# A change to a kernel

A Trainium2 kernel in raw Bass. Each change is traced through the code before it is run; then its result is given, and at the end why.

## The inputs

From the reference program:

~~~python
kernel_name = 'mk_flamingo_gated_d2_seqx_r8_8e7300'
~~~

The reference program's inputs, by name, type and shape:

~~~text
x: float32 [64, 64, 128]
ctx_1024: float32 [64, 64, 128]
g_xattn: float32 [2]
g_ffn: float32 [2]
L0_xattn_Wq: float32 [128, 128]
L0_xattn_bq: float32 [128]
L0_xattn_Wk: float32 [128, 128]
L0_xattn_bk: float32 [128]
L0_xattn_Wv: float32 [128, 128]
L0_xattn_bv: float32 [128]
L0_xattn_Wff: float32 [128, 128]
L0_xattn_bff: float32 [128]
L0_ffn_W_up: float32 [64, 1024]
L0_ffn_A_up: float32 [64, 64, 32]
L0_ffn_B_up: float32 [64, 64, 32]
L0_ffn_scale_up: float32 [1]
L0_ffn_bias_up: float32 [4096]
L0_ffn_W_down: float32 [64, 4096]
L0_ffn_A_down: float32 [64, 32, 64]
L0_ffn_B_down: float32 [64, 32, 64]
L0_ffn_scale_down: float32 [1]
L0_ffn_bias_down: float32 [1024]
L1_xattn_Wq: float32 [128, 128]
L1_xattn_bq: float32 [128]
L1_xattn_Wk: float32 [128, 128]
L1_xattn_bk: float32 [128]
L1_xattn_Wv: float32 [128, 128]
L1_xattn_bv: float32 [128]
L1_ffn_Wg: float32 [4, 128]
L1_ffn_bg: float32 [4]
L1_ffn_Wi: float32 [512, 128]
L1_ffn_Wo: float32 [128, 512]
L1_ffn_A: float32 [4, 4, 128]
L1_ffn_B: float32 [4, 512, 4]
~~~

## The kernel

This version passes the check below. Parts that the changes do not touch are left out, as marked.

~~~python
from contextlib import ExitStack
import concourse.bass as bass
from concourse import mybir
F32 = mybir.dt.float32
BF16 = mybir.dt.bfloat16
U32 = mybir.dt.uint32
I32 = mybir.dt.int32
ALU = mybir.AluOpType
ACT = mybir.ActivationFunctionType
AX_X = mybir.AxisListType.X
ROWS, D = 4096, 128
TILES = ROWS // 128
CHUNK = 4
W = CHUNK * D
CHUNKS = TILES // CHUNK
EXPERTS = 64
EPS = 1e-5
NEWTON = 3
KEEP_UP, KEEP_UP2, KEEP_DOWN, KEEP_DOWN2 = 40, 16, 16, 16
SCALE = float(D) ** -0.5
HIDDEN, FC = 512, 4
LORA_E, LORA_R = 4, 4
LR = LORA_E * LORA_R
PROJ = LORA_E + LR
def spread(ap, axis, n):
    u = ap.unsqueeze(axis)
    shape = list(u.shape)
    shape[axis] = n
    return u.broadcast_to(shape)
def flamingo_kernel(nc, x_in, ctx_in, consts, gates, rows, cols, attn_w, w_up_router, w_down_router,
                    a_up, b_up, a_down, b_down, bias_up, bias_down, wi_t, wo_t, wg_a, lora_b, out):
    with ExitStack() as ctx:
        def sb(name, n, dt=F32, p=128):
            return ctx.enter_context(nc.sbuf_tensor(name, [p, n], dt))
        def sem(name):
            return ctx.enter_context(nc.semaphore(name))
        banks = ctx.enter_context(nc.psum_tensor("banks", [128, 8, 512], F32))
# ... lines 38 to 54 left out
        ident_b = sb("ident_b", 128, BF16)
        stat = sb("stat", 2 * CHUNK * 6)
        mv = sb("mv", 2 * 2 * CHUNK * 2)
        rstd = sb("rstd", 6 * CHUNK)
        shift = sb("shift", 6 * CHUNK)
        mx = sb("mx", CHUNK)
        newton = sb("newton", 4 * CHUNK)
        negm = sb("negm", 2 * CHUNK)
        rsum = sb("rsum", 2 * CHUNK)
        rinv = sb("rinv", CHUNK)
        v8 = sb("v8", 32)
        ix8 = sb("ix8", 32, U32)
        idx = sb("idx", 8)
# ... lines 68 to 85 left out
        def step_buf(region, at, n, k):
            return region[:, at + (k % n) * W:at + (k % n) * W + W]
        def ctx_ring(L, k):
            return step_buf(region_h, 4096, 4, k) if L == 0 else step_buf(region_t, 2048, 4, k)
        A = region_a
# ... lines 91 to 131 left out
        H = region_h
        f_ln = lambda k: step_buf(H, 0, 2, k)
# ... lines 134 to 160 left out
        l_rest = H[:, T0 + 512:T0 + 640]
        l_parts = H[:, T0 + 640:T0 + 1024].bitcast(BF16)
# ... lines 163 to 176 left out
        m_stats, m_ln, m_lnT_pe, m_lnT, m_xt = (sem("m_stats"), sem("m_ln"), sem("m_lnT_pe"),
                                                sem("m_lnT"), sem("m_xt"))
        ru = {n: sem(f"ru_{n}") for n in "log_pe log lgT_pe gap egap oh oh_pe ohT_a ohT_d prb pb_pe pb".split()}
# ... lines 180 to 193 left out
        ff = {n: sem(f"ff_{n}") for n in fnames}
        stored = sem("stored")
        dve_step, pool_step = sem("dve_step"), sem("pool_step")
        block = ctx.enter_context(nc.Block())
        def here(k):
            return 0 <= k < CHUNKS
        ATT_STEPS = [range(CHUNKS + 5), range(CHUNKS + 3)]
        FF_STEPS = range(CHUNKS + 3)
        UP_CASTS = {8: (0,), 9: (1,), 10: (2,), 11: (3, 4), 12: (5, 6, 7)}
        UP_RESTS = {9: (0,), 10: (1,), 12: (2, 3)}
        ATT1_EARLY = {3: 0, 6: 1}
        FF_EARLY = {8: 0, 9: 1}
        SPLIT = 8
        def split_cast(act, n, raw, hm, lo):
            tb, stage = ((0, 0), (1, 0), (0, 1), (0, 2), (1, 1), (1, 2), (0, 3), (1, 3))[n]
            src = raw[:, tb * 2048:(tb + 1) * 2048]
            if stage == 1:
                act.wait_ge(split_pool, tb + 1)
            if stage == 3:
                act.wait_ge(split_pool, tb + 3)
            dst, part = ((hm[tb], slice(0, 128)), (hm[tb], slice(64, 128)), (lo[tb], slice(0, 64)),
                         (lo[tb], slice(0, 64)))[stage]
            act.activation(dst[part, :], src[part, :], ACT.Copy).then_inc(split_act, 1)
        def split_rest(pool, n, raw, hm, lo):
            tb, part = n % 2, slice(0, 128) if n < 2 else slice(0, 64)
            src = raw[part, tb * 2048:(tb + 1) * 2048]
            pool.wait_ge(split_act, (1, 2, 4, 6)[n])
            pool.tensor_tensor(src, src, (hm if n < 2 else lo)[tb][part, :], ALU.subtract
                               ).then_inc(split_pool, 1)
        def x_blocks(t):
            return (x_bd(t).rearrange("p (n x g i) -> p n x g i", n=4, x=2, g=4),
                    xT[:, t * 128:(t + 1) * 128].rearrange("p (n i) -> p n i", n=4))
        def q_out(L, k, eng):
            S = att[L]
            eng.wait_ge(S["q_pe"], k + 1)
            if k >= 2:
                eng.wait_ge(S["s_pe"], k - 1)
            if L == 0:
                eng.tensor_scalar(qT_s(L, k), banks[:, 3, :], bq[L], None, ALU.add).then_inc(S["q"], 1)
            else:
                eng.activation(qT_s(L, k), banks[:, 3, :], ACT.Identity, bias=bq[L]).then_inc(S["q"], 1)
        def linker(eng, step_sem):
            count = [0]
            def link(ins):
                count[0] += 1
                ins.then_inc(step_sem, 1)
                eng.wait_ge(step_sem, count[0])
            return link
        @block.sync
        def _(sp):
            sp.dma_start(x_res[:, 0:W].rearrange("p (t d) -> p t d", t=CHUNK),
                         x_in[0:CHUNK].rearrange("t p d -> p t d")).then_inc(x_in_sem[0], 16)
            sp.dma_start(const[:, :], consts).then_inc(consts_in, 16)
            sp.dma_start(ctx_ring(0, 0).rearrange("p (t d) -> p t d", t=CHUNK),
                         ctx_in[0:CHUNK].rearrange("t p d -> p t d")).then_inc(ctx_in_sem[0], 16)
            sp.dma_start(w_att[:, :], attn_w).then_inc(weights_in, 16)
            sp.dma_start(gate[:, :], gates.broadcast_to([128, 6])).then_inc(small_in, 16)
            sp.dma_start(row_c[:, :], rows.broadcast_to([128, 260])).then_inc(small_in, 16)
            sp.dma_start(col_c[:, :], cols).then_inc(small_in, 16)
            for k in range(1, CHUNKS):
                for i in range(k, k + 1) if k < 4 else range(4, CHUNKS) if k == 4 else ():
                    sp.dma_start(x_res[:, i * W:(i + 1) * W].rearrange("p (t d) -> p t d", t=CHUNK),
                                 x_in[i * CHUNK:(i + 1) * CHUNK].rearrange("t p d -> p t d")
                                 ).then_inc(x_in_sem[i], 16)
                if k >= 4:
                    sp.wait_ge(att[0]["u_pe"], k - 3)
                sp.dma_start(ctx_ring(0, k).rearrange("p (t d) -> p t d", t=CHUNK),
                             ctx_in[k * CHUNK:(k + 1) * CHUNK].rearrange("t p d -> p t d")
                             ).then_inc(ctx_in_sem[k % 4], 16)
                if k == 2:
                    for tb, table in enumerate((b_up, a_up)):
                        for half in range(2):
                            sp.dma_start(raw_up[64 * half:64 * half + 64, tb * 2048:tb * 2048 + 2048],
                                         table).then_inc(up_raw_in, 16)
                if k == 3:
                    sp.dma_start(wu, w_up_router).then_inc(router_in, 16)
                    for half in range(2):
                        sp.dma_start(bup[64 * half:64 * half + 64, :], bias_up).then_inc(router_in, 16)
                    sp.dma_start(bias_rows[:, :], bias_down).then_inc(router_in, 16)
            sp.wait_ge(g_pe, 32)
            for tb, table in enumerate((a_down, b_down)):
                for half in range(2):
                    sp.dma_start(raw_dn[64 * half:64 * half + 64, tb * 2048:tb * 2048 + 2048],
                                 table).then_inc(down_raw_in, 16)
            sp.wait_ge(s2_pe, TILES // 2)
            for half in range(2):
                sp.dma_start(wd_bd[64 * half:64 * half + 64, :].rearrange("p (j x e) -> p j x e", j=64, x=2)[:, :, half, :],
                             w_down_router).then_inc(wd_in, 16)
            sp.wait_ge(split_act, SPLIT + 6)
            for k in range(CHUNKS):
                if k >= 4:
                    sp.wait_ge(att[1]["u_pe"], k - 3)
                sp.dma_start(ctx_ring(1, k).rearrange("p (t d) -> p t d", t=CHUNK),
                             ctx_in[k * CHUNK:(k + 1) * CHUNK].rearrange("t p d -> p t d")
                             ).then_inc(ctx_in_sem[k % 4], 16)
                if k == 3:
                    sp.wait_ge(d1_pe, TILES)
                    sp.dma_start(wi_s, wi_t).then_inc(lora_in, 16)
                    sp.dma_start(wo_s, wo_t).then_inc(lora_in, 16)
                    sp.dma_start(wga_s, wg_a).then_inc(lora_in, 16)
                    for i in range(6):
                        sp.dma_start(lb_raw[i * LR:(i + 1) * LR, :], lora_b).then_inc(lora_in, 16)
            for k in range(CHUNKS):
                sp.wait_ge(ff["y"], k + 1)
                sp.dma_start(out[k * CHUNK:(k + 1) * CHUNK].rearrange("t p d -> p t d"),
                             x_res[:, k * W:(k + 1) * W].rearrange("p (t d) -> p t d", t=CHUNK)
                             ).then_inc(stored, 16)
            sp.wait_ge(stored, 16 * CHUNKS)
        @block.gpsimd
        def _(pool):
            link = linker(pool, pool_step)
            chains = [0]
            def rstd_chain(ks, home, done, used):
                n = CHUNK * len(ks)
                m = mv[:, 16 * (chains[0] % 2):16 * (chains[0] % 2) + 2 * n].rearrange("p (t c) -> p t c", c=2)
                var, half = newton[:, 0:n], newton[:, 2 * CHUNK:2 * CHUNK + n]
                y = rstd[:, home:home + n]
                chains[0] += 1
                pool.wait_ge(mv_ready, chains[0])
                if used:
                    pool.wait_ge(*used)
                link(pool.tensor_scalar(var, m[:, :, 1], EPS, None, ALU.add))
                link(pool.tensor_scalar(y.bitcast(I32), var.bitcast(I32), -0.5, float(0x5F3759DF),
                                        ALU.mult, ALU.add))
                for i in range(NEWTON):
                    link(pool.tensor_tensor(half, y, y, ALU.mult))
                    link(pool.tensor_tensor(half, half, var, ALU.mult))
                    link(pool.tensor_scalar(half, half, -0.5, 1.5, ALU.mult, ALU.add))
                    link(pool.tensor_tensor(y, half, y, ALU.mult))
                link(pool.tensor_tensor(half, m[:, :, 0], y, ALU.mult))
                link(pool.tensor_scalar(shift[:, home:home + n], half, -1.0, None, ALU.mult))
                pool.nop().then_inc(done, 1)
            def pair_chain(p, S, before):
                used = (S["ln"], 2 * p - 2) if p >= 2 else (before["ln"], 2 * p + 6) if before else None
                rstd_chain((2 * p, 2 * p + 1), 2 * CHUNK * (p % 2), S["stats"], used)
            def lora_factors(n):
                pick = lambda c: sel[:, c:c + 1].broadcast_to([96, HIDDEN])
                if n == 0:
# ... lines 332 to 343 left out
                elif n == 5:
                    link(pool.tensor_tensor(lb_part, lb_part, lb_mid, ALU.add))
                    pool.tensor_tensor(lb_part, lb_part, lb_hi, ALU.add).then_inc(ff["lb"], 1)
                    pool.wait_ge(ff["lb"], 1)
            def attention_step(L, j):
                S, before = att[L], att[0] if L else None
                if L == 0 and j == 0:
                    pair_chain(0, S, before)
                    pool.wait_ge(bias_ready, 2)
                if j % 2 == 0 and here(j + 2) and (L, j) != (1, 0):
                    pair_chain(j // 2 + 1, S, before)
                k = j
                if here(k):
                    pool.wait_ge(S["ln"], k + 1)
                    xk = x_res[:, k * W:(k + 1) * W].rearrange("p (t d) -> p t d", t=CHUNK)
                    pool.tensor_tensor(xk, xk, spread(bias_x[:, L * 128:(L + 1) * 128], 1, CHUNK),
                                       ALU.add).then_inc(S["xb"], 1)
                    pool.wait_ge(S["xb"], k + 1)
                k = j - 3
                if here(k) and L == 0:
                    rstd_chain((k,), CHUNK * (4 + k % 2), m_stats, (m_ln, k - 1) if k >= 2 else None)
                elif L == 1 and j in (6, 7):
                    pair_chain(j - 6, ff, att[1])
                if L == 1 and 3 <= j < 9:
                    lora_factors(j - 3)
                for n in UP_RESTS.get(j, ()) if L == 0 else ():
                    split_rest(pool, n, raw_up, up_hm, up_lo)
                    pool.wait_ge(split_pool, n + 1)
# ... lines 372 to 411 left out
            def ff_step(j):
                k = j - 2
                if here(k):
                    for fc in range(FC):
                        part = slice(fc * W, (fc + 1) * W)
                        pool.wait_ge(ff["h2"], FC * k + fc + 1)
                        pool.wait_ge(ff["h1"], FC * k + fc + 1)
                        if k >= 2 and fc == 0:
                            pool.wait_ge(ff["o_pe"], k - 1)
                        pool.tensor_tensor(h_s(k)[:, part], h1_s[:, part], h2_s[:, part], ALU.add).then_inc(ff["h"], 1)
                if j % 2 == 0 and here(j + 4):
                    pair_chain(j // 2 + 2, ff, att[1])
            for t in range(TILES):
# ... lines 425 to 427 left out
                xt = x_res[:, t * 128:(t + 1) * 128]
                pool.tensor_tensor(xt, xt, y_r(t), ALU.add).then_inc(x2, 1)
                if t - 24 in ATT1_EARLY:
                    attention_step(1, ATT1_EARLY[t - 24])
            for j in ATT_STEPS[1]:
                if j >= len(ATT1_EARLY):
                    attention_step(1, j)
                if j in FF_EARLY:
                    ff_step(FF_EARLY[j])
            for j in FF_STEPS[len(FF_EARLY):]:
                ff_step(j)
        @block.scalar
        def _(act):
            def copy(dst, src):
                return act.activation(dst, src, ACT.Copy)
            act.wait_ge(small_in, 48)
            act.activation(tgate[:, :], gate[:, 0:4], ACT.Tanh).then_inc(gates_ready, 1)
            def normalise(dst, k, pairs, stats_sem, done_sem):
                act.wait_ge(stats_sem, k // 2 + 1 if pairs else k + 1)
                for i in range(CHUNK):
                    j = CHUNK * (k % 4 if pairs else 4 + k % 2) + i
                    ins = act.activation(dst[:, i * D:(i + 1) * D], x_res[:, k * W + i * D:k * W + (i + 1) * D],
                                         ACT.Identity, bias=shift[:, j:j + 1], scale=rstd[:, j:j + 1])
                ins.then_inc(done_sem, 1)
            def attention_step(L, j):
                S = att[L]
                if j == 0:
                    if L == 1:
                        act.wait_ge(db_pe, 32)
                    normalise(ln_s(L, 0), 0, True, S["stats"], S["ln"])
                k = j - 3
                if here(k):
                    act.wait_ge(S["pt_pe"], k + 1)
                    if k >= 2:
                        act.wait_ge(S["u_pe"], k - 1)
                    copy(pT_s(L, k), banks[:, 5, :]).then_inc(S["pt"], 1)
                k = j
                if here(k):
                    act.wait_ge(S["ctxT_pe"], k + 1)
                    if k >= 2:
                        act.wait_ge(S["k_pe"], k - 1)
                    copy(ctxT_s(L, k), banks[:, 0, :]).then_inc(S["ctxT"], 1)
                k = j - 2
                if here(k):
                    act.wait_ge(S["sm"], k + 1)
                    if k >= 2:
                        act.wait_ge(S["pt_pe"], k - 1)
                        act.wait_ge(S["x"], k - 1)
                    for i in range(CHUNK):
                        j2 = (k % 2) * CHUNK + i
                        ins = act.activation(prob_s(L, k)[:, i * D:(i + 1) * D], sm_s(L, k)[:, i * D:(i + 1) * D],
                                             ACT.Exp, bias=negm[:, j2:j2 + 1], scale=SCALE,
                                             accum_out=rsum[:, j2:j2 + 1])
                    ins.then_inc(S["prob"], 1)
                k = j - 1
                if here(k):
                    act.wait_ge(S["k_pe"], k + 1)
                    if k >= 2:
                        act.wait_ge(S["s_pe"], k - 1)
                    act.activation(kT_s(L, k), banks[:, 2, :], ACT.Identity, bias=bk[L]).then_inc(S["k"], 1)
                    if L == 1:
                        q_out(L, k, act)
                k = j - 5
                if L == 0 and here(k):
                    act.wait_ge(m_lnT_pe, k + 1)
                    copy(lnT_all[:, k * W:(k + 1) * W], banks[:, 0, :]).then_inc(m_lnT, 1)
                k = j + 1
                if here(k):
                    if k >= 2:
                        act.wait_ge(S["lnT_pe"], k - 1)
                    normalise(ln_s(L, k), k, True, S["stats"], S["ln"])
                k = j - 4
                if L == 0 and here(k):
                    if k >= 2:
                        act.wait_ge(m_lnT_pe, k - 1)
                        act.wait_ge(m_xt, k - 1)
                    normalise(mln_s(k), k, False, m_stats, m_ln)
                for n in UP_CASTS.get(j, ()) if L == 0 else ():
                    if n == 0:
                        act.wait_ge(up_raw_in, 64)
                    split_cast(act, n, raw_up, up_hm, up_lo)
            for j in ATT_STEPS[0]:
                attention_step(0, j)
            act.wait_ge(ru["log_pe"], 3)
            copy(logT_up.rearrange("p (q t n) -> p t q n", q=4, n=4),
                 banks[0:64, 2, :].rearrange("p (t q n) -> p t q n", q=4, n=4)).then_inc(ru["log"], 1)
            act.wait_ge(ru["gap"], 1)
            act.activation(egap[:, :], gap[:, :], ACT.Exp).then_inc(ru["egap"], 1)
            act.wait_ge(ru["oh_pe"], 1)
            copy(oh_up_T[:, 0:512].rearrange("p (s P x) -> p s x P", s=2, x=2),
                 banks[:, 4, :].rearrange("p (s x P) -> p s x P", s=2, x=2)).then_inc(ru["ohT_a"], 1)
            def x_blocks_out(t):
                if t >= 3:
                    act.wait_ge(s1_pe, t - 2)
                if t == 2:
                    act.wait_ge(tables_up, 2)
                dst, src = x_blocks(t)
                for g in range(3):
                    for x in range(2):
                        q = (g // 2) * 2 + x
                        ins = copy(dst[32 * g:32 * g + 32, :, x, g, :], src[32 * q:32 * q + 32, :, :])
                ins.then_inc(xbd_ready, 1)
# ... lines 530 to 575 left out
                    copy(dst[0:64, 4 * v:4 * v + 4, :, :, 0], src[0:64]).then_inc(da_act, 1)
                for v in range(0, 8, 2):
                    act.wait_ge(db_pe, 8 * k + v + 1)
                    dst = b_nat.rearrange("p (m s o) -> p o s m", m=64, s=2)
                    src = banks[:, v % 4, :].rearrange("p (o s m) -> p o s m", o=4, s=2)
                    copy(dst[:, 4 * v:4 * v + 4, :, :], src).then_inc(db_act, 1)
            def ff_step(j):
                if j == 0:
                    normalise(f_ln(0), 0, True, ff["stats"], ff["ln"])
                k = j
                if here(k):
                    act.wait_ge(ff["lnT_pe"], k + 1)
                    if k >= 3:
                        act.wait_ge(ff["z2_pe"], FC * (k - 2))
                    copy(f_lnT(k), banks[:, 0, :]).then_inc(ff["lnT"], 1)
                k = j - 1
                if here(k):
                    act.wait_ge(ff["exp_in"], k + 1)
                    act.activation(r_exp, r_sh, ACT.Exp).then_inc(ff["exp"], 1)
                k = j + 1
                if here(k):
                    if k >= 2:
                        act.wait_ge(ff["lnT_pe"], k - 1)
                    normalise(f_ln(k), k, True, ff["stats"], ff["ln"])
                k = j - 1
                if here(k):
                    low = l_low.rearrange("p (m c) -> p m c", c=LR)
                    rest = l_rest.rearrange("p (m c) -> p m c", c=LR)
                    parts = l_parts.rearrange("p (m six c) -> p m six c", m=2 * CHUNK, six=6)
                    act.wait_ge(ff["low"], k + 1)
                    if k >= 1:
                        act.wait_ge(ff["lora_pe"], k)
                    copy(parts[:, :, 0, :], low).then_inc(ff["hi"], 1)
                    copy(parts[:, :, 2, :], low)
                    copy(parts[:, :, 4, :], low)
                    act.wait_ge(ff["rest"], 2 * k + 1)
                    copy(parts[:, :, 1, :], rest)
                    copy(parts[:, :, 3, :], rest).then_inc(ff["mid"], 1)
                k = j - 2
                if here(k):
                    for fc in range(FC):
                        act.wait_ge(ff["z1_pe"], FC * k + fc + 1)
                        if k >= 1 and fc == 0:
                            act.wait_ge(ff["h"], FC * k)
                        act.activation(h1_s[:, fc * W:(fc + 1) * W], banks[:, 4 + (FC * k + fc) % 3, :],
                                       ACT.Relu).then_inc(ff["h1"], 1)
                k = j - 1
                if here(k):
                    act.wait_ge(ff["rest"], 2 * k + 2)
                    copy(parts[:, :, 5, :], rest).then_inc(ff["parts"], 1)
                    act.wait_ge(ff["ratio_pe"], k + 1)
                    if k >= 1:
                        act.wait_ge(ff["h2"], FC * k)
                    copy(ratio_T, banks[:, 3, :]).then_inc(ff["ratio"], 1)
                    act.wait_ge(ff["lora_pe"], k + 1)
                    if k >= 2:
                        act.wait_ge(ff["z2_pe"], FC * (k - 1))
                    copy(lora_T(k), banks[0:96, 2, :].bitcast(BF16)).then_inc(ff["lora"], 1)
            for j in ATT_STEPS[1]:
                attention_step(1, j)
                if j in FF_EARLY:
                    ff_step(FF_EARLY[j])
            for j in FF_STEPS[len(FF_EARLY):]:
                ff_step(j)
        @block.vector
        def _(dve):
            link = linker(dve, dve_step)
            handed = [0]
            stats_of = []
            def statistics(ks, done, count):
                n = handed[0]
                handed[0] += 1
                stats_of.append((done, count))
                tiles = [k * CHUNK + i for k in ks for i in range(CHUNK)]
                for i, t in enumerate(tiles):
                    ins = dve.bn_stats(stat[:, 6 * i:6 * i + 6], x_res[:, t * D:(t + 1) * D])
                link(ins)
                if n >= 2:
                    dve.wait_ge(*stats_of[n - 2])
                for i in range(len(tiles)):
                    at = 16 * (n % 2) + 2 * i
                    ins = dve.bn_aggr(mv[:, at:at + 2], stat[:, 6 * i:6 * i + 6])
                ins.then_inc(mv_ready, 1)
                dve.wait_ge(mv_ready, n + 1)
            def stats(L, p):
                for k in (2 * p, 2 * p + 1):
                    if L == 0:
                        dve.wait_ge(x_in_sem[k], 16)
                    else:
                        dve.wait_ge(x2, CHUNK * (k + 1))
                statistics((2 * p, 2 * p + 1), att[L]["stats"], p + 1)
            def attention_step(L, j):
                S = att[L]
                if L == 0 and j == 0:
                    stats(0, 0)
                k = j - 5
                if L == 0 and here(k):
                    dve.wait_ge(m_ln, k + 1)
                    for i in range(CHUNK):
                        t = k * CHUNK + i
                        ins = dve.transpose(
                            xT[:, t * 128:(t + 1) * 128].rearrange("p (n b r) -> p b n r", n=4, b=4),
# ... lines 678 to 722 left out
                if here(k):
# ... lines 724 to 731 left out
                        ins = dve.scalar_tensor_tensor(xt, banks[:, 7, i * D:(i + 1) * D], rinv[:, i:i + 1],
                                                       xt, ALU.mult, ALU.add)
                    ins.then_inc(S["x"], 1)
                    if L == 0:
                        dve.wait_ge(S["x"], k + 1)
                        statistics((k,), m_stats, k + 1)
                    elif j in (6, 7):
                        dve.wait_ge(S["x"], 2 * (j - 6) + 2)
                        statistics((2 * (j - 6), 2 * (j - 6) + 1), ff["stats"], j - 5)
            dve.wait_ge(small_in, 48)
            dve.tensor_copy(vff_tmp[:, 0:128], spread(bv0[:, 0], 1, 128)).then_inc(bv_ready, 1)
            dve.wait_ge(consts_in, 16)
            dve.tensor_copy(ident_b[:, :], ident).then_inc(ident_b_ready, 1)
            for j in ATT_STEPS[0]:
                attention_step(0, j)
# ... lines 747 to 859 left out
                    if k >= 2 and j == 4:
                        stats(1, k - 2)
                    if k == 3 and j in ATT1_EARLY:
                        attention_step(1, ATT1_EARLY[j])
            m16 = lambda ap: ap.rearrange("p (m c) -> p m c", c=LR)
            parts = lambda i: l_parts.rearrange("p (m six c) -> p m six c", m=2 * CHUNK, six=6)[:, :, i, :]
            def ff_step(j):
                k = j - 1
                if here(k):
                    dve.wait_ge(ff["proj_pe"], k + 1)
                    pk = proj(k).rearrange("p (t c) -> p t c", c=PROJ)
                    pp = banks[:, 1, 0:CHUNK * PROJ].rearrange("p (t c) -> p t c", c=PROJ)
                    dve.tensor_tensor(pk[:, :, 0:LORA_E], pp[:, :, 0:LORA_E],
# ... lines 873 to 901 left out
                    if k >= 1:
                        dve.wait_ge(ff["ratio_pe"], k)
                    dve.tensor_reduce(r_ratio, e3(r_pick), AX_X, ALU.add).then_inc(ff["ratio_w"], 1)
                    link(dve.tensor_reduce(r_sum, e3(r_exp), AX_X, ALU.add))
                    link(dve.reciprocal(r_inv, r_sum))
                    link(dve.tensor_scalar(r_w0(k), r_inv, tgate[:, 3:4], None, ALU.mult))
                    dve.wait_ge(ff["hi"], k + 1)
                    dve.tensor_tensor(m16(l_rest), m16(l_low), parts(0), ALU.subtract).then_inc(ff["rest"], 1)
                k = j - 3
                if here(k):
                    dve.wait_ge(ff["o_pe"], k + 1)
                    for i in range(CHUNK):
                        xt = x_res[:, k * W + i * D:k * W + (i + 1) * D]
# ... lines 915 to 918 left out
                if here(k):
                    dve.wait_ge(ff["ratio"], k + 1)
                    for fc in range(FC):
# ... lines 922 to 926 left out
                        if here(k + 1) and fc == 0:
                            dve.wait_ge(ff["mid"], k + 2)
                            dve.tensor_tensor(m16(l_rest), m16(l_rest), parts(1), ALU.subtract
                                              ).then_inc(ff["rest"], 1)
                elif k == -1:
                    dve.wait_ge(ff["mid"], 1)
                    dve.tensor_tensor(m16(l_rest), m16(l_rest), parts(1), ALU.subtract).then_inc(ff["rest"], 1)
                if j % 2 == 0 and here(j + 4):
                    dve.wait_ge(att[1]["x"], j + 6)
                    statistics((j + 4, j + 5), ff["stats"], j // 2 + 3)
            for j in ATT_STEPS[1]:
                if j >= len(ATT1_EARLY):
                    attention_step(1, j)
                if j in FF_EARLY:
                    ff_step(FF_EARLY[j])
            for j in FF_STEPS[len(FF_EARLY):]:
                ff_step(j)
        @block.tensor
        def _(pe):
            def tiles4(fn):
                for i in range(CHUNK):
                    ins = fn(slice(i * D, (i + 1) * D))
                return ins
            def keep_clock(n):
                for i in range(n):
                    pe.matmul(banks[:, 7, 0:128], ident_b[:, :], ident_b[:, :], start=True, stop=True)
            def transpose4(bank, src):
                return tiles4(lambda c: pe.transpose(banks[:, bank, c], src[:, c], ident))
            def router_up(k0, k1):
                if k0 == 0:
                    pe.wait_ge(router_in, 16 * 4)
                    pe.wait_ge(att[0]["k"], CHUNKS)
                pe.wait_ge(m_lnT, k1)
                tok = lnT_all.rearrange("p (n r) -> p n r", r=8)
                n = slice(k0 * 64, k1 * 64)
                for r in range(8):
                    ins = pe.matmul(banks[0:64, 2, n], wu[:, r * 64:(r + 1) * 64], tok[:, n, r],
                                    start=(r == 0), stop=(r == 7))
                ins.then_inc(ru["log_pe"], 1)
            def attention_step(L, j):
                S = att[L]
# ... lines 968 to 1026 left out
                if here(k):
# ... lines 1028 to 1033 left out
                    tiles4(lambda c: pe.matmul(banks[:, 7, c], uT_s(L, k)[:, c], wout[L],
                                               start=True, stop=True)).then_inc(S["o_pe"], 1)
                if L == 0 and j == CHUNKS + 1:
                    router_up(0, 4)
                if L == 0 and j == CHUNKS + 3:
                    router_up(4, 6)
            for j in ATT_STEPS[0]:
                attention_step(0, j)
            router_up(6, 8)
            pe.wait_ge(ru["log"], 1)
            for q in range(4):
                ins = pe.transpose(banks[:, 3, q * 64:(q + 1) * 64], logT_up[:, q * 128:(q + 1) * 128], ident[0:64, 0:64])
            ins.then_inc(ru["lgT_pe"], 1)
            pe.wait_ge(att[0]["x"], CHUNKS)
            pe.wait_ge(ident_b_ready, 1)
            keep_clock(KEEP_UP)
            pe.wait_ge(ru["oh"], 1)
            pe.wait_ge(ident_b_ready, 1)
            oh = oh_up.rearrange("p (k x s e) -> p k x s e", k=2, x=2, s=2)
# ... lines 1053 to 1206 left out
                                                    b_nat[:, at:at + 32],
                                                    u_bd(t)[:, (m * 2 + s) * 64:(m * 2 + s + 1) * 64],
                                                    start=(s == 0), stop=(s == 1))
                        ins.then_inc(d2_pe, 1)
                    if k == 3 and j in ATT1_EARLY:
                        attention_step(1, ATT1_EARLY[j])
            def ff_step(j):
                if j == 0:
                    pe.wait_ge(lora_in, 16 * 9)
                k = j
                if here(k):
                    pe.wait_ge(ff["ln"], k + 1)
                    if k >= 1:
                        pe.wait_ge(ff["lnT"], k)
                    transpose4(0, f_ln(k)).then_inc(ff["lnT_pe"], 1)
                k = j - 3
                if here(k):
# ... lines 1224 to 1237 left out
                    def slot0(fc, k=k, lv=lv):
                        n = FC * k + fc
                        f = slice(fc * 128, (fc + 1) * 128)
                        if n >= 3:
                            pe.wait_ge(ff["h2"], n - 2)
                        pe.matmul(banks[:, 4 + n % 3, :], wi_s[:, f], f_lnT(k), start=True, stop=False)
                        pe.matmul(banks[:, 4 + n % 3, :], lb_part[:, f], lv[:, 0, :], start=False, stop=True,
                                  ).then_inc(ff["z1_pe"], 1)
                    def slot1(fc, k=k, lv=lv):
                        n = FC * k + fc
                        f = slice(fc * 128, (fc + 1) * 128)
                        pe.wait_ge(ff["h1"], n + 1)
                        pe.matmul(banks[:, 4 + n % 3, :], lb_part[:, f], lv[:, 1, :], start=False, stop=True,
                                  skip_group_check=True).then_inc(ff["z2_pe"], 1)
# ... lines 1252 to 1263 left out
                    for i in range(CHUNK):
                        ins = pe.matmul(banks[:, 1, i * PROJ:(i + 1) * PROJ], f_lnT(k)[:, i * D:(i + 1) * D],
                                        wga_s, start=True, stop=True)
                    ins.then_inc(ff["proj_pe"], 1)
                if here(j - 2):
                    slot1(3)
                k = j - 1
                if here(k):
                    pe.wait_ge(ff["ratio_w"], k + 1)
                    if k >= 1:
                        pe.wait_ge(ff["ratio"], k)
                    for i in range(CHUNK):
                        ins = pe.matmul(banks[:, 3, i * D:(i + 1) * D],
                                        r_ratio[:, i:i + 1].broadcast_to([128, 128]), ident, start=True, stop=True)
                    ins.then_inc(ff["ratio_pe"], 1)
                    pe.wait_ge(ff["parts"], k + 1)
                    if k >= 1:
                        pe.wait_ge(ff["lora"], k)
                    lp = l_parts.rearrange("p (m c) -> p m c", m=2 * CHUNK)
                    lb = banks[0:96, 2, :].bitcast(BF16).rearrange("p (m c) -> p m c", m=2 * CHUNK)
                    for m in range(2 * CHUNK):
                        ins = pe.transpose(lb[:, m, :], lp[:, m, :], ident_b[:, :])
                    ins.then_inc(ff["lora_pe"], 1)
            for j in ATT_STEPS[1]:
                if j >= len(ATT1_EARLY):
                    attention_step(1, j)
                if j in FF_EARLY:
                    ff_step(FF_EARLY[j])
            pe.wait_ge(ff["lb"], 1)
            for n in ("s_ev", "pt", "u", "x"):
                pe.wait_ge(att[1][n], CHUNKS)
            for j in FF_STEPS[len(FF_EARLY):]:
                ff_step(j)
def kernel(**inputs):
    import numpy as np
    import concourse.bacc as bacc
    from concourse import mybir as _mybir
    from concourse.bass_utils import run_bass_kernel_spmd
    v = {k: np.asarray(a) for k, a in inputs.items()}
    f32 = np.float32
    r = np.arange(128)
    same = (r[:, None] // 64) == (r[None, :] // 64)
    e4 = np.arange(4)
    consts = np.zeros((128, 472), f32)
    consts[:, 0:128] = np.eye(128, dtype=f32)
    consts[:, 128:256] = np.where(same & (r[None, :] <= r[:, None]), 0.0, -1e30)
    consts[:, 256:384] = np.where(same, 0.0, -1e30)
    consts[:, 384:448] = np.arange(64)
    consts[:, 448:464] = (e4[None, :] < e4[:, None]).reshape(-1)
    consts[:, 464:466] = np.arange(2)
    place = r[:96] // 16
    for c, places in enumerate(((0, 1, 5), (2, 3), (4,))):
        consts[:96, 466 + c] = np.isin(place, places)
    def t(name):
        return v[name].T
    arrays = {
        "x": v["x"].reshape(TILES, 128, D),
        "ctx": v["ctx_1024"].reshape(TILES, 128, D),
        "consts": consts,
        "gates": np.concatenate([v["g_xattn"], v["g_ffn"], v["L0_ffn_scale_up"], v["L0_ffn_scale_down"]])[None, :],
        "rows": np.concatenate([v["L0_xattn_bff"], v["L1_xattn_bv"], v["L1_ffn_bg"]])[None, :],
        "cols": np.stack([v["L0_xattn_bq"], v["L0_xattn_bk"], v["L0_xattn_bv"], v["L1_xattn_bq"],
                          v["L1_xattn_bk"]], axis=1),
        "attn_w": np.concatenate([t("L0_xattn_Wq"), t("L0_xattn_Wk"), t("L0_xattn_Wff"), v["L0_xattn_Wv"],
                                  t("L1_xattn_Wq"), t("L1_xattn_Wk"), t("L1_xattn_Wv")], axis=1),
        "w_up_router": v["L0_ffn_W_up"].reshape(64, 8, 128).transpose(2, 1, 0).reshape(128, 512),
        "w_down_router": v["L0_ffn_W_down"].reshape(64, 64, 64).transpose(1, 2, 0),
        "a_up": v["L0_ffn_A_up"].reshape(64, 64, 8, 4).transpose(0, 1, 3, 2).reshape(64, 2048),
        "b_up": v["L0_ffn_B_up"].reshape(64, 2048),
        "a_down": v["L0_ffn_A_down"].reshape(64, 2048),
        "b_down": v["L0_ffn_B_down"].reshape(64, 2048),
        "bias_up": v["L0_ffn_bias_up"].reshape(64, 64),
        "bias_down": np.tile(v["L0_ffn_bias_down"].reshape(8, 128), (16, 1)),
        "wi_t": t("L1_ffn_Wi"),
        "wo_t": v["L1_ffn_Wo"].T.reshape(FC, 128, D).transpose(1, 0, 2).reshape(128, FC * D),
        "wg_a": np.concatenate([t("L1_ffn_Wg"), v["L1_ffn_A"].reshape(LR, D).T], axis=1),
        "lora_b": v["L1_ffn_B"].transpose(0, 2, 1).reshape(LR, HIDDEN),
    }
    nc = bacc.Bacc("TRN2", target_bir_lowering=False, num_devices=1)
    feed, args = {}, []
    for name, a in arrays.items():
        a = np.ascontiguousarray(a)
        feed[f"in_{name}"] = a
        args.append(nc.dram_tensor(f"in_{name}", a.shape, _mybir.dt.from_np(a.dtype), kind="ExternalInput").ap())
    res = nc.dram_tensor("out_x", (TILES, 128, D), _mybir.dt.float32, kind="ExternalOutput").ap()
    flamingo_kernel(nc, *args, res)
    got = run_bass_kernel_spmd(nc, [feed], core_ids=[0])
    return got.results[0]["out_x"].reshape(64, 64, D)
~~~

## The check

Each version is built for the chip and then run in the instruction-level simulator with its race detector on. The run must end, and the outputs must be finite and agree with the reference within bounds. A version can fail by a data race, a semaphore race, a deadlock, NaN or inf, wrong values, a read of memory that it has not written, or a refusal by the build. The simulator fills memory that was never written with NaN and refuses most reads of bytes that still belong to an earlier tile. The race detector takes semaphore waits and drains, with what follows from them, as order. Queue order serves between TensorE's matmuls and transposes, except in the row-tile case below; on another engine it does not order a compute instruction's write after an earlier compute instruction's read, whatever the distance. It also counts as data races, when nothing orders them, two engines on one PSUM bank and 32-partition quadrant, reads included; two matmuls from different row tiles of one tiling mode into one bank and quadrant; and two Pool instructions in which different Q7 cores both read or both write the same 16 partitions, the cores being counted from each operand's start partition. A wait on an engine's compute instruction covers its earlier compute instructions. Most reads of SBUF or PSUM bytes last written under another tensor's name are refused, padding included.

## Change 1, to the kernel above

~~~diff
--- before.py
+++ after.py
@@ -16,7 +16,8 @@
 EXPERTS = 64
 EPS = 1e-5
 NEWTON = 3
-KEEP_UP, KEEP_UP2, KEEP_DOWN, KEEP_DOWN2 = 40, 16, 16, 16
+KEEP_UP, KEEP_UP2, KEEP_DOWN, KEEP_DOWN2 = 24, 16, 16, 16
+KEEP_TAIL = 12
 SCALE = float(D) ** -0.5
 HIDDEN, FC = 512, 4
 LORA_E, LORA_R = 4, 4
@@ -58,7 +59,7 @@
         rstd = sb("rstd", 6 * CHUNK)
         shift = sb("shift", 6 * CHUNK)
         mx = sb("mx", CHUNK)
-        newton = sb("newton", 4 * CHUNK)
+        newton = sb("newton", 8 * CHUNK)
         negm = sb("negm", 2 * CHUNK)
         rsum = sb("rsum", 2 * CHUNK)
         rinv = sb("rinv", CHUNK)
@@ -199,10 +200,9 @@
             return 0 <= k < CHUNKS
         ATT_STEPS = [range(CHUNKS + 5), range(CHUNKS + 3)]
         FF_STEPS = range(CHUNKS + 3)
-        UP_CASTS = {8: (0,), 9: (1,), 10: (2,), 11: (3, 4), 12: (5, 6, 7)}
-        UP_RESTS = {9: (0,), 10: (1,), 12: (2, 3)}
+        UP_CASTS = {2: (0,), 3: (1,), 4: (2,), 8: (3,), 9: (4,), 10: (5,), 11: (6,), 12: (7,)}
+        UP_RESTS = {3: (0,), 4: (1,), 9: (2,), 11: (3,)}
         ATT1_EARLY = {3: 0, 6: 1}
-        FF_EARLY = {8: 0, 9: 1}
         SPLIT = 8
         def split_cast(act, n, raw, hm, lo):
             tb, stage = ((0, 0), (1, 0), (0, 1), (0, 2), (1, 1), (1, 2), (0, 3), (1, 3))[n]
@@ -223,6 +223,24 @@
         def x_blocks(t):
             return (x_bd(t).rearrange("p (n x g i) -> p n x g i", n=4, x=2, g=4),
                     xT[:, t * 128:(t + 1) * 128].rearrange("p (n i) -> p n i", n=4))
+        def inverse_std(eng, link, scratch, n, ks, home, done, used):
+            w = CHUNK * len(ks)
+            m = mv[:, 16 * (n % 2):16 * (n % 2) + 2 * w].rearrange("p (t c) -> p t c", c=2)
+            var, half = scratch[:, 0:w], scratch[:, 2 * CHUNK:2 * CHUNK + w]
+            y = rstd[:, home:home + w]
+            if used:
+                eng.wait_ge(*used)
+            link(eng.tensor_scalar(var, m[:, :, 1], EPS, None, ALU.add))
+            link(eng.tensor_scalar(y.bitcast(I32), var.bitcast(I32), -0.5, float(0x5F3759DF), ALU.mult, ALU.add))
+            for i in range(NEWTON):
+                link(eng.tensor_tensor(half, y, y, ALU.mult))
+                link(eng.tensor_tensor(half, half, var, ALU.mult))
+                link(eng.tensor_scalar(half, half, -0.5, 1.5, ALU.mult, ALU.add))
+                link(eng.tensor_tensor(y, half, y, ALU.mult))
+            link(eng.tensor_tensor(half, m[:, :, 0], y, ALU.mult))
+            link(eng.tensor_scalar(shift[:, home:home + w], half, -1.0, None, ALU.mult))
+            eng.nop().then_inc(done, 1)
+        M_ON_VECTOR = (6, 7)
         def q_out(L, k, eng):
             S = att[L]
             eng.wait_ge(S["q_pe"], k + 1)
@@ -304,25 +322,9 @@
             link = linker(pool, pool_step)
             chains = [0]
             def rstd_chain(ks, home, done, used):
-                n = CHUNK * len(ks)
-                m = mv[:, 16 * (chains[0] % 2):16 * (chains[0] % 2) + 2 * n].rearrange("p (t c) -> p t c", c=2)
-                var, half = newton[:, 0:n], newton[:, 2 * CHUNK:2 * CHUNK + n]
-                y = rstd[:, home:home + n]
                 chains[0] += 1
                 pool.wait_ge(mv_ready, chains[0])
-                if used:
-                    pool.wait_ge(*used)
-                link(pool.tensor_scalar(var, m[:, :, 1], EPS, None, ALU.add))
-                link(pool.tensor_scalar(y.bitcast(I32), var.bitcast(I32), -0.5, float(0x5F3759DF),
-                                        ALU.mult, ALU.add))
-                for i in range(NEWTON):
-                    link(pool.tensor_tensor(half, y, y, ALU.mult))
-                    link(pool.tensor_tensor(half, half, var, ALU.mult))
-                    link(pool.tensor_scalar(half, half, -0.5, 1.5, ALU.mult, ALU.add))
-                    link(pool.tensor_tensor(y, half, y, ALU.mult))
-                link(pool.tensor_tensor(half, m[:, :, 0], y, ALU.mult))
-                link(pool.tensor_scalar(shift[:, home:home + n], half, -1.0, None, ALU.mult))
-                pool.nop().then_inc(done, 1)
+                inverse_std(pool, link, newton[:, 0:4 * CHUNK], chains[0] - 1, ks, home, done, used)
             def pair_chain(p, S, before):
                 used = (S["ln"], 2 * p - 2) if p >= 2 else (before["ln"], 2 * p + 6) if before else None
                 rstd_chain((2 * p, 2 * p + 1), 2 * CHUNK * (p % 2), S["stats"], used)
@@ -348,7 +350,7 @@
             def attention_step(L, j):
                 S, before = att[L], att[0] if L else None
                 if L == 0 and j == 0:
-                    pair_chain(0, S, before)
+                    chains[0] += 1
                     pool.wait_ge(bias_ready, 2)
                 if j % 2 == 0 and here(j + 2) and (L, j) != (1, 0):
                     pair_chain(j // 2 + 1, S, before)
@@ -360,7 +362,9 @@
                                        ALU.add).then_inc(S["xb"], 1)
                     pool.wait_ge(S["xb"], k + 1)
                 k = j - 3
-                if here(k) and L == 0:
+                if k in M_ON_VECTOR and L == 0:
+                    chains[0] += 1
+                elif here(k) and L == 0:
                     rstd_chain((k,), CHUNK * (4 + k % 2), m_stats, (m_ln, k - 1) if k >= 2 else None)
                 elif L == 1 and j in (6, 7):
                     pair_chain(j - 6, ff, att[1])
@@ -432,9 +436,11 @@
             for j in ATT_STEPS[1]:
                 if j >= len(ATT1_EARLY):
                     attention_step(1, j)
-                if j in FF_EARLY:
-                    ff_step(FF_EARLY[j])
-            for j in FF_STEPS[len(FF_EARLY):]:
+                if j == CHUNKS:
+                    ff_step(0)
+                if j == CHUNKS + 1:
+                    ff_step(1)
+            for j in FF_STEPS[2:]:
                 ff_step(j)
         @block.scalar
         def _(act):
@@ -502,13 +508,15 @@
                         act.wait_ge(m_lnT_pe, k - 1)
                         act.wait_ge(m_xt, k - 1)
                     normalise(mln_s(k), k, False, m_stats, m_ln)
+                if L == 1 and j == CHUNKS - 1:
+                    normalise(f_ln(0), 0, True, ff["stats"], ff["ln"])
                 for n in UP_CASTS.get(j, ()) if L == 0 else ():
                     if n == 0:
                         act.wait_ge(up_raw_in, 64)
                     split_cast(act, n, raw_up, up_hm, up_lo)
             for j in ATT_STEPS[0]:
                 attention_step(0, j)
-            act.wait_ge(ru["log_pe"], 3)
+            act.wait_ge(ru["log_pe"], 4)
             copy(logT_up.rearrange("p (q t n) -> p t q n", q=4, n=4),
                  banks[0:64, 2, :].rearrange("p (t q n) -> p t q n", q=4, n=4)).then_inc(ru["log"], 1)
             act.wait_ge(ru["gap"], 1)
@@ -579,9 +587,7 @@
                     dst = b_nat.rearrange("p (m s o) -> p o s m", m=64, s=2)
                     src = banks[:, v % 4, :].rearrange("p (o s m) -> p o s m", o=4, s=2)
                     copy(dst[:, 4 * v:4 * v + 4, :, :], src).then_inc(db_act, 1)
-            def ff_step(j):
-                if j == 0:
-                    normalise(f_ln(0), 0, True, ff["stats"], ff["ln"])
+            def ff_front(j):
                 k = j
                 if here(k):
                     act.wait_ge(ff["lnT_pe"], k + 1)
@@ -597,11 +603,12 @@
                     if k >= 2:
                         act.wait_ge(ff["lnT_pe"], k - 1)
                     normalise(f_ln(k), k, True, ff["stats"], ff["ln"])
+            def ff_back(j):
+                rest = l_rest.rearrange("p (m c) -> p m c", c=LR)
+                parts = l_parts.rearrange("p (m six c) -> p m six c", m=2 * CHUNK, six=6)
                 k = j - 1
                 if here(k):
                     low = l_low.rearrange("p (m c) -> p m c", c=LR)
-                    rest = l_rest.rearrange("p (m c) -> p m c", c=LR)
-                    parts = l_parts.rearrange("p (m six c) -> p m six c", m=2 * CHUNK, six=6)
                     act.wait_ge(ff["low"], k + 1)
                     if k >= 1:
                         act.wait_ge(ff["lora_pe"], k)
@@ -633,10 +640,15 @@
                     copy(lora_T(k), banks[0:96, 2, :].bitcast(BF16)).then_inc(ff["lora"], 1)
             for j in ATT_STEPS[1]:
                 attention_step(1, j)
-                if j in FF_EARLY:
-                    ff_step(FF_EARLY[j])
-            for j in FF_STEPS[len(FF_EARLY):]:
-                ff_step(j)
+                if j == CHUNKS:
+                    ff_front(0)
+                    ff_back(0)
+                if j == CHUNKS + 1:
+                    ff_front(1)
+            ff_back(1)
+            for j in FF_STEPS[2:]:
+                ff_front(j)
+                ff_back(j)
         @block.vector
         def _(dve):
             link = linker(dve, dve_step)
@@ -668,6 +680,7 @@
                 S = att[L]
                 if L == 0 and j == 0:
                     stats(0, 0)
+                    inverse_std(dve, link, newton[:, 4 * CHUNK:8 * CHUNK], 0, (0, 1), 0, S["stats"], None)
                 k = j - 5
                 if L == 0 and here(k):
                     dve.wait_ge(m_ln, k + 1)
@@ -735,6 +748,9 @@
                     if L == 0:
                         dve.wait_ge(S["x"], k + 1)
                         statistics((k,), m_stats, k + 1)
+                        if k in M_ON_VECTOR:
+                            inverse_std(dve, link, newton[:, 4 * CHUNK:8 * CHUNK], handed[0] - 1, (k,),
+                                        CHUNK * (4 + k % 2), m_stats, (m_ln, 6))
                     elif j in (6, 7):
                         dve.wait_ge(S["x"], 2 * (j - 6) + 2)
                         statistics((2 * (j - 6), 2 * (j - 6) + 1), ff["stats"], j - 5)
@@ -863,7 +879,7 @@
                         attention_step(1, ATT1_EARLY[j])
             m16 = lambda ap: ap.rearrange("p (m c) -> p m c", c=LR)
             parts = lambda i: l_parts.rearrange("p (m six c) -> p m six c", m=2 * CHUNK, six=6)[:, :, i, :]
-            def ff_step(j):
+            def ff_front(j):
                 k = j - 1
                 if here(k):
                     dve.wait_ge(ff["proj_pe"], k + 1)
@@ -905,6 +921,9 @@
                     link(dve.tensor_reduce(r_sum, e3(r_exp), AX_X, ALU.add))
                     link(dve.reciprocal(r_inv, r_sum))
                     link(dve.tensor_scalar(r_w0(k), r_inv, tgate[:, 3:4], None, ALU.mult))
+            def ff_back(j):
+                k = j - 1
+                if here(k):
                     dve.wait_ge(ff["hi"], k + 1)
                     dve.tensor_tensor(m16(l_rest), m16(l_low), parts(0), ALU.subtract).then_inc(ff["rest"], 1)
                 k = j - 3
@@ -937,19 +956,24 @@
             for j in ATT_STEPS[1]:
                 if j >= len(ATT1_EARLY):
                     attention_step(1, j)
-                if j in FF_EARLY:
-                    ff_step(FF_EARLY[j])
-            for j in FF_STEPS[len(FF_EARLY):]:
-                ff_step(j)
+                if j == CHUNKS:
+                    ff_front(0)
+                    ff_back(0)
+                if j == CHUNKS + 1:
+                    ff_front(1)
+            ff_back(1)
+            for j in FF_STEPS[2:]:
+                ff_front(j)
+                ff_back(j)
         @block.tensor
         def _(pe):
             def tiles4(fn):
                 for i in range(CHUNK):
                     ins = fn(slice(i * D, (i + 1) * D))
                 return ins
-            def keep_clock(n):
+            def keep_clock(n, bank=7):
                 for i in range(n):
-                    pe.matmul(banks[:, 7, 0:128], ident_b[:, :], ident_b[:, :], start=True, stop=True)
+                    pe.matmul(banks[:, bank, 0:128], ident_b[:, :], ident_b[:, :], start=True, stop=True)
             def transpose4(bank, src):
                 return tiles4(lambda c: pe.transpose(banks[:, bank, c], src[:, c], ident))
             def router_up(k0, k1):
@@ -1037,9 +1061,13 @@
                     router_up(0, 4)
                 if L == 0 and j == CHUNKS + 3:
                     router_up(4, 6)
+                if L == 0 and j == CHUNKS + 4:
+                    keep_clock(KEEP_TAIL, 3)
+                    router_up(6, 7)
+                    keep_clock(KEEP_TAIL, 3)
             for j in ATT_STEPS[0]:
                 attention_step(0, j)
-            router_up(6, 8)
+            router_up(7, 8)
             pe.wait_ge(ru["log"], 1)
             for q in range(4):
                 ins = pe.transpose(banks[:, 3, q * 64:(q + 1) * 64], logT_up[:, q * 128:(q + 1) * 128], ident[0:64, 0:64])
@@ -1210,7 +1238,7 @@
                         ins.then_inc(d2_pe, 1)
                     if k == 3 and j in ATT1_EARLY:
                         attention_step(1, ATT1_EARLY[j])
-            def ff_step(j):
+            def ff_front(j):
                 if j == 0:
                     pe.wait_ge(lora_in, 16 * 9)
                 k = j
@@ -1267,6 +1295,7 @@
                     ins.then_inc(ff["proj_pe"], 1)
                 if here(j - 2):
                     slot1(3)
+            def ff_back(j):
                 k = j - 1
                 if here(k):
                     pe.wait_ge(ff["ratio_w"], k + 1)
@@ -1287,13 +1316,18 @@
             for j in ATT_STEPS[1]:
                 if j >= len(ATT1_EARLY):
                     attention_step(1, j)
-                if j in FF_EARLY:
-                    ff_step(FF_EARLY[j])
+                if j == CHUNKS:
+                    ff_front(0)
+                    ff_back(0)
+                if j == CHUNKS + 1:
+                    ff_front(1)
+            ff_back(1)
             pe.wait_ge(ff["lb"], 1)
             for n in ("s_ev", "pt", "u", "x"):
                 pe.wait_ge(att[1][n], CHUNKS)
-            for j in FF_STEPS[len(FF_EARLY):]:
-                ff_step(j)
+            for j in FF_STEPS[2:]:
+                ff_front(j)
+                ff_back(j)
 def kernel(**inputs):
     import numpy as np
     import concourse.bacc as bacc
~~~

### Trace

1. Hunks in order.
   - KEEP_UP becomes 24 and KEEP_TAIL is new.
   - `newton` grows from 16 to 32 columns.
   - UP_CASTS and UP_RESTS are spread over steps 2 to 12, and FF_EARLY goes.
   - `inverse_std` is shared by Pool and Vector. Vector takes layer-0 pair 0 (`att[0]["stats"]`) and the m chains 6 and 7 (`m_stats`), and Pool skips those with `chains[0] += 1`.
   - ACT's `normalise(f_ln(0)...)` moves to the end of layer-1 step 7.
   - The router splits into (6,7) and (7,8), `log_pe` is waited to 4, and filler matmuls go to bank 3.
   - `ff_step` becomes front and back on ACT, Vector and PE, with `ff_back(1)` after layer-1 step 10.

2. Scratch. Pool gets `newton[:, 0:4 * CHUNK]`, columns 0 to 15; Vector gets 16 to 31. With w = 8, var takes 0:8 and half takes 8:16 of each slice. The slices are disjoint, and each is written before it is read.

3. Is Vector's pair 0 chain ordered against its input? `statistics` ends with `dve.wait_ge(mv_ready, n + 1)`, so mv slot 0 has landed. Every arithmetic step goes through `link`, which waits for its completion, so a same-engine read-after-write is covered as the Trainium skill's VectorE page demands. The nop is a sequencer instruction, and the PSUM page warns that a nop increment is no completion signal. Here the last `link` waits before the nop, so the increment follows the shift write. The operands are fp32 or int32 in SBUF, and both start in partition 0.

4. Does `att[0]["stats"]` now have two incrementers that can swap? Pool's first increment is pair 1, with `chains[0]` going 1 to 2 and a wait on mv_ready >= 2. Vector raises mv_ready to 2 only after its own pair 0 chain and nop in program order. So value 1 is always Vector's and 2 is Pool's. The reuse of mv slot 0 by statistics n=2 waits `stats_of[0]`, stats >= 1. The next writer of rstd 0:8 is Pool pair 2, which waits ln >= 2.

5. `m_stats` for k = 6 and 7. Pool gives 1 to 6. Vector's chain for k=6 waits `(m_ln, 6)`: ACT's normalise of k=5 needed m_stats >= 6, so all Pool increments precede the seventh. The eighth follows on Vector itself. Homes are 16 for k=6 (last user k=4) and 20 for k=7 (last user k=5), and both are read before m_ln 6. Pool's count reaches 1 + 3 + 8 = 12, and Vector hands over 12 as well, so parity stays equal. For the Vector call, n = `handed[0] - 1`, the batch just made.

6. Can the m_ln wait deadlock? Pool's matching step puts this at Vector step 9. ACT normalises k=5 at its step 9, needing m_stats 6 (Pool step 8), m_lnT_pe 4 (an earlier PE step) and m_xt 4 (an earlier Vector step). Before that, ACT step 9 asks for pt_pe 7, sm 8, x 6 and m_lnT_pe 5. x 6 is chunk 5, one step earlier. sm for chunk 7 lies in lines left out; ACT's prob schedule of k = j - 2 fits a sm no later than step 9 and ahead of x. No printed line makes these depend on Vector's k=6 chain.

7. Casts. ACT's raw tables arrive from SP at k == 2, which no earlier wait delays; ACT waits up_raw_in >= 64 at n = 0.
   - Cast 0 at step 2, cast 1 at 3, rest 0 at 3 (split_act 1), cast 2 at 4 (split_pool 1), rest 1 at 4 (split_act 2).
   - Middle: cast 3 at 8, cast 4 at 9 (split_pool 2), rest 2 at 9 (split_act 4).
   - End: cast 5 at 10, cast 6 at 11 (split_pool 3), rest 3 at 11 (split_act 6), cast 7 at 12 (split_pool 4).
   - Each wait names an earlier step of the other engine, or an item that waits on nothing from the waiting one. ACT step 4 already waits on m_stats 1, which Pool raises just before rest 0. No cycle arises.

8. Do up_hm and up_lo overlap buffers still live in steps 2 to 10? Their definitions are among the lines left out. The hm casts moved to the early steps and the lo casts stayed at 8 and later. This stays open.

9. Router. `log_pe` receives one increment each from (0,4), (4,6), (6,7), (7,8), four in all; ACT waits 4. Call (6,7) at step 12 waits m_lnT 7, which ACT gives at step 11. Columns 384:448 and 448:512 of bank 2 are disjoint closed groups, so the bit clearing by each start, described on the skill's PSUM page, hurts no sum.

10. Filler in bank 3 before `pe.wait_ge(ident_b_ready, 1)`: is ident_b written? Vector copies it before its attention steps, and PE must already have waited on later Vector results: router_up(6,7) itself waits on m_lnT, but the first filler precedes it. In step 9, `router_up(0, 4)` waited m_lnT >= 4, which leads back through ACT and m_stats to Vector's statistics, which come after the copy. That closes the read. Bank 3's earlier user is q: layer-0 Vector reads it in `q_out`. The same m_lnT chain through chunk 3 does not reach q 7, but router_up(4,6) at step 11 waits m_lnT 6: chunk 5's x on Vector at step 8. q for chunk 7 is read at step j = k or k + 1 in left-out lines; the scores of chunk 7, issued by PE before the filler at step 12, need that q written. So the read is behind PE by then.

11. Front and back. For j = 0 and every j >= 2 front is followed directly by back, as before. For j = 1, attention step 10 intervenes on ACT, Vector and PE alike. ACT's front gives exp; Vector's front consumes it; low, hi, rest and mid handshakes sit in backs except low. No attention step waits on an ff back. `rest` and `parts` are hoisted on ACT, so the third block has them; PE's slot1(3) stays in the front with its definition. Banks 2 and 3 are now used by ff_back(1) later than before.

12. f_ln(0) at ACT step 7: ff stats 1 comes from Pool step 6, which needs Vector's x >= 2 batch at step 6 and att[1] ln 6 from ACT step 4. No cycle. x_res chunk 0 is final. The destination is region_h 0:512; whether a layer-1 attention buffer lies there is left out. PE's earlier expert reads are covered, since ACT has waited on layer-1 pt_pe. PE's transpose still waits ff ln 1.

13. Forecast. No fault was found on the printed lines. The riskiest new access is Vector's write of rstd and `m_stats` beside Pool, closed by `(m_ln, 6)`. What remains is the unseen overlap of the early casts and of f_ln(0), where a data race would be the first failure. The version is expected to pass.

Verdict before the run: it passes the check (chance of passing: 75 in 100).

### Result

The version passed the check.

## Why change 1 passed

A near version failed with a semaphore race:

~~~text
SemaphoreRace: DVE (I-2823) increments semaphore 169:m_stats from 6 to 7 and is not ordered after Activation (I-1416)'s wait for it >= 6, which can be met by Pool (I-483) (incremented it to 6) and also by this update: on hardware the wait may pass after either.
~~~

From that version to this one:

~~~diff
--- before.py
+++ after.py
@@ -751,5 +751,5 @@
                         if k in M_ON_VECTOR:
                             inverse_std(dve, link, newton[:, 4 * CHUNK:8 * CHUNK], handed[0] - 1, (k,),
-                                        CHUNK * (4 + k % 2), m_stats, (m_ln, k - 1))
+                                        CHUNK * (4 + k % 2), m_stats, (m_ln, 6))
                     elif j in (6, 7):
                         dve.wait_ge(S["x"], 2 * (j - 6) + 2)
~~~

The easiest place to break is the shared `m_stats`. Pool still raises it for chunks 0 to 5, giving values 1 to 6, while Vector now raises it for `M_ON_VECTOR = (6, 7)`. ACT's `normalise` of chunk 5 waits for 6.

Vector's call passes `(m_ln, 6)` as `used`, so `eng.wait_ge(*used)` holds its increment until ACT has normalised chunk 5. That normalise began only after its wait for 6 passed. While ACT waits for 6, therefore, only Pool can supply it. Vector then supplies both 7 and 8 in its own order.

The near version passed `(m_ln, k - 1)`. For chunk 6 that is 5, which proves only that chunk 4 was normalised. The message names exactly that: DVE's increment "from 6 to 7" is not ordered after Activation's "wait for it >= 6", which Pool's increment or this one can meet. For chunk 7, `k - 1` is already 6, so the edit changes chunk 6 alone.

Deciding rule: an increment by another engine that a wait does not count but that could help to meet it must be ordered after that wait, or after the increments that the wait counted; here it was ordered after neither. On a chip (not run), ACT could start chunk 5 before Pool had finished its `rstd` and `shift`.

The trace in hindsight. The forecast was right. Step 5 decided it: it cites `(m_ln, 6)` for chunk 6, derives that `m_stats` 6 was already consumed, and so places all Pool increments before the seventh. Its count of 12 for Pool's `chains[0]` against 12 Vector batches holds.

Step 8 is false in "The hm casts moved to the early steps": cast 4 has stage 1, which writes `hm[1]`, and it runs at step 9; only casts 0, 1 and 2 run at steps 2 to 4.

Steps 6 and 10 place Vector's work and chunk 7's scores by left-out lines. Steps 8 and 12 left the overlaps of the early casts and of `f_ln(0)` open; the pass settles both for the simulator only, and it likewise bears out the absence of a deadlock.

To carry over. When the last part of a chain that raises one semaphore moves to a second engine, check that the new engine's first increment waits for proof that the consumer's wait for the last old value has passed, or that the old engine has made the increments which that wait counts; a bound one lower, as in the `k - 1` here, leaves that wait open to both engines.
